# A change to a kernel

A Trainium2 kernel in Tile. Each change is traced through the code before it is run; then its result is given, and at the end why.

## The inputs

From the reference program:

~~~python
kernel_name = 'mk_seq_postln_d1_jaxref_r8_9871b7'
_drawn_inputs = setup_inputs
def setup_inputs(seed: int=0):
    np.random.seed(seed)
    _w = jnp.asarray
    def _L0_attn_setup():
        import jax, jax.numpy as jnp
        import numpy as np
        N_LAYER = 12
        N_HEAD = 16
        N_EMBD = 128
        key = jax.random.key(seed)
        k0, k1, k2 = jax.random.split(key, 3)
        B, T, C = (4, 256, N_EMBD)
        inputs_embeds = jax.random.normal(k0, (B, T, C), dtype=jnp.float32)
        Wqkv = jax.random.normal(k1, (N_LAYER, 3 * C, C), dtype=jnp.float32) * 0.0002
        bqkv = jnp.zeros((N_LAYER, 3 * C), dtype=jnp.float32)
        Wproj = jax.random.normal(k2, (N_LAYER, C, C), dtype=jnp.float32) * 0.0002
        bproj = jnp.zeros((N_LAYER, C), dtype=jnp.float32)
        return {'inputs_embeds': inputs_embeds, 'Wqkv': Wqkv, 'bqkv': bqkv, 'Wproj': Wproj, 'bproj': bproj}
    _L0_attn_in = _L0_attn_setup()
    def _L0_ffn_setup():
        import jax, jax.numpy as jnp
        import numpy as np
        DIM = 128
        HIDDEN = 384
        SCALE = 1.0 / 127.0
        def _dequant(w_int, dtype):
            return w_int.astype(dtype) * jnp.asarray(SCALE, dtype)
        key = jax.random.key(seed)
        k_x, k_g, k_u, k_d = jax.random.split(key, 4)
        x = jax.random.normal(k_x, (4, 256, DIM), dtype=jnp.float32)
        w_gate = jax.random.randint(k_g, (HIDDEN, DIM), -127, 128, dtype=jnp.int32)
        w_up = jax.random.randint(k_u, (HIDDEN, DIM), -127, 128, dtype=jnp.int32)
        w_down = jax.random.randint(k_d, (DIM, HIDDEN), -127, 128, dtype=jnp.int32)
        return {'x': x, 'w_gate': w_gate, 'w_up': w_up, 'w_down': w_down}
    _L0_ffn_in = _L0_ffn_setup()
    _d = {'L0_attn_inputs_embeds': _L0_attn_in['inputs_embeds'], 'L0_attn_Wqkv': _L0_attn_in['Wqkv'], 'L0_attn_bqkv': _L0_attn_in['bqkv'], 'L0_attn_Wproj': _L0_attn_in['Wproj'], 'L0_attn_bproj': _L0_attn_in['bproj'], 'L0_ffn_w_gate': _L0_ffn_in['w_gate'], 'L0_ffn_w_up': _L0_ffn_in['w_up'], 'L0_ffn_w_down': _L0_ffn_in['w_down']}
    _x0 = _d['L0_attn_inputs_embeds']
    _d['L0_attn_inputs_embeds'] = jax.random.normal(jax.random.fold_in(jax.random.key(seed), 1), (16, 256, 128), dtype=_x0.dtype)
    del _x0
    return _d
def setup_inputs(seed=0):
    import zlib
    import numpy as np
    out = dict(_drawn_inputs(seed))
    spreads = {'L0_attn_bqkv': (0.0, 0.8), 'L0_attn_bproj': (0.0, 0.1)}
    factors = {'L0_attn_Wqkv': 8.0, 'L0_attn_Wproj': 8.0}
    for name, (base, spread) in spreads.items():
        noise = np.random.default_rng([zlib.crc32(name.encode()), seed]).standard_normal(out[name].shape)
        drawn = base * np.exp(spread * noise) if base else spread * noise
        out[name] = jnp.asarray(drawn.astype(out[name].dtype))
    for name, factor in factors.items():
        out[name] = (out[name] * factor).astype(out[name].dtype)
    return out
~~~

## The kernel

This version passes the check below.

~~~python
import math
from contextlib import ExitStack
import concourse.bass as bass
import concourse.tile as tile
from concourse import mybir
from concourse.masks import make_identity
from concourse._compat import with_exitstack
F32 = mybir.dt.float32
F32R = mybir.dt.float32r
BF16 = mybir.dt.bfloat16
I32 = mybir.dt.int32
AF = mybir.ActivationFunctionType
ALU = mybir.AluOpType
AX = mybir.AxisListType
PSUM = bass.MemoryType.PSUM
L = 12
B = 16
T = 256
C = 128
H = 16
D = C // H
NH = 3
PB = 2
NP = B // PB
W = C + 2
QSCALE = 1.0 / 127.0
EPS = 1e-5
WSLOTS = 3
RAW = 3
NB = 2
N = PB * T
K = N // 128
WARM = 20
FOFF = -0.5
FSTEP = 0.225
LSTEP = 0.1
WLEAD = 0.6
TAILW = 0.00015
WINDOW = 30
PE, ACT, DVE, POOL, SP = "pe", "act", "dve", "pool", "sp"
AFTER = {PE: 270, ACT: 160, DVE: 200, POOL: 180, SP: 2000}
TO_PE = 300
class Val:
    def __init__(self, kind=None):
        self.kind, self.slot = kind, None
        self.writers, self.readers, self.ops, self.left = [], [], [], 0
class Op:
    def __init__(self, n, costs, emit, prio):
        self.n, self.costs, self.emit, self.prio = n, costs, emit, prio
        self.end = self.engine = None
        self.deps, self.users, self.vals = set(), [], []
class Plan:
    def __init__(self, slots):
        self.slots, self.ops = slots, []
    def op(self, costs, emit, reads=(), writes=(), prio=0.0):
        o = Op(len(self.ops), costs, emit, prio)
        for v in reads:
            o.deps.update(v.writers)
        for v in writes:
            o.deps.update(v.writers, v.readers)
            v.writers, v.readers = [o], []
        for v in reads:
            if v not in writes:
                v.readers.append(o)
        o.vals = list(dict.fromkeys([*reads, *writes]))
        for v in o.vals:
            if v.kind:
                v.left += 1
                v.ops.append(o)
        for d in o.deps:
            d.users.append(o)
        self.ops.append(o)
    def run(self):
        free = dict.fromkeys(AFTER, 0.0)
        slots = {k: [(0.0, i) for i in range(n)] for k, n in self.slots.items()}
        left = {o: len(o.deps) for o in self.ops}
        for o in reversed(self.ops):
            o.tail = min(o.costs.values()) + 300 + max((u.tail for u in o.users), default=0)
        ready = [o for o in self.ops if not left[o]]
        takes = lambda o: [v for v in o.vals if v.kind and v.slot is None]
        while ready:
            found = []
            for o in ready:
                if any(not slots[v.kind] for v in takes(o)):
                    continue
                held = max((min(slots[v.kind])[0] for v in takes(o)), default=0.0)
                best = None
                for e, c in o.costs.items():
                    t = max(free[e], held)
                    for d in o.deps:
                        wait = TO_PE if e == PE and d.engine in (ACT, DVE, POOL) else 30 if d.engine == e == PE else AFTER[d.engine]
                        t = max(t, d.end + wait)
                    if best is None or t + c < best[1]:
                        best = (t, t + c, e)
                found.append((best, o))
            assert found, "no slot is free"
            first = min(b[0] for b, _ in found)
            (_, end, e), o = min(((b, o) for b, o in found if b[0] <= first + WINDOW), key=lambda x: (x[1].prio - TAILW * x[1].tail, -x[1].tail, x[1].n))
            o.engine, o.end = e, end
            free[e] = end
            ready.remove(o)
            for v in takes(o):
                s = min(slots[v.kind])
                slots[v.kind].remove(s)
                v.slot = s[1]
            o.emit(e)
            for v in o.vals:
                if v.kind:
                    v.left -= 1
                    if not v.left:
                        slots[v.kind].append((max(x.end for x in v.ops) + 200, v.slot))
            for u in o.users:
                left[u] -= 1
                if not left[u]:
                    ready.append(u)
        assert all(o.end is not None for o in self.ops)
        self.span = max(free.values())
def mm32(n=C):
    return 4 * max(n, 96) / 2.4 + 5
def mmr(n):
    return max(107, n / 2.4 + 3)
def act(n, sbuf=False, pointers=0):
    return (94 if sbuf else 51) + 93 * pointers + n / 1.2
def dve(n, fast=False):
    return 69 + n / (1.92 if fast else 0.96)
def pool(n):
    return 147 + 2.1 * n
def flat(t):
    return t.rearrange("p a b -> p (a b)")
@with_exitstack
def linear_attention_ffn_kernel(ctx: ExitStack, tc: tile.TileContext, x, xt, wall, wq0, bias, wg, wu, wd, out):
    nc = tc.nc
    sb = ctx.enter_context(tc.tile_pool(name="sb", bufs=1))
    ps = ctx.enter_context(tc.tile_pool(name="ps", bufs=1, space=PSUM))
    new = lambda name, shape, dt=F32: sb.tile([128, *shape], dt, name=name)
    plan = Plan({"bank": 8, "raw": RAW, "weights": WSLOTS, "parts": WSLOTS})
    banks = [ps.tile([128, 512], F32, name=f"bank{i}") for i in range(8)]
    bank = lambda v: banks[v.slot]
    def copy(e, dst, src):
        if e == ACT:
            nc.scalar.copy(dst, src)
        else:
            (nc.vector if e == DVE else nc.gpsimd).tensor_copy(dst, src)
    def sub(e, dst, a, b):
        (nc.vector if e == DVE else nc.gpsimd).tensor_tensor(dst, a, b, ALU.subtract)
    def mul(e, dst, a, b):
        (nc.vector if e == DVE else nc.gpsimd).tensor_tensor(dst, a, b, ALU.mult)
    zero = new("zero", [128], BF16)
    nc.vector.memset(zero, 0.0)
    for _ in range(WARM):
        nc.tensor.matmul(banks[7][:, :128], zero, zero, start=True, stop=True)
    tst = new("tst", [B, W])
    nc.gpsimd.memset(tst[:, :, C:], 0.0)
    ident = new("ident", [128])
    make_identity(nc, ident)
    nc.vector.tensor_copy(tst[:, :, 0:C], ident.unsqueeze(1).to_broadcast([128, B, C]))
    mhalf = new("mhalf", [K])
    nc.gpsimd.memset(mhalf, -0.5)
    nc.scalar.activation(new("warm", [1]), mhalf[:, 0:1], AF.Silu)
    mask = new("mask", [128])
    nc.gpsimd.memset(mask, 1.0 / math.sqrt(D))
    m3 = mask.rearrange("p (h d) -> p h d", d=D)
    nc.gpsimd.affine_select(m3, m3, pattern=[[-D, H], [0, D]], compare_op=ALU.is_ge, fill=0.0, base=0, channel_multiplier=1)
    nc.gpsimd.affine_select(m3, m3, pattern=[[D, H], [0, D]], compare_op=ALU.is_ge, fill=0.0, base=D - 1, channel_multiplier=-1)
    center = new("center", [128])
    nc.gpsimd.tensor_scalar(center, ident, 1.0, -1.0 / C, ALU.mult, ALU.add)
    centerb = new("centerb", [128], BF16)
    nc.vector.tensor_copy(centerb, center)
    ones = sb.tile([3, C], BF16, name="ones")
    nc.gpsimd.memset(ones, 1.0)
    xts = [new(f"xt{p}", [PB * T]) for p in range(NP)]
    vx = [Val() for _ in range(NP)]
    bcol = new("bcol", [L, 4])
    wq0s = new("wq0s", [C])
    vbias, vwq0 = Val(), Val()
    def load(dst, src, vs, prio, kb=256):
        plan.op({SP: kb * 5}, lambda e: nc.sync.dma_start(dst, src), [], vs, prio)
    qgvs = [new(f"qgv{p}", [PB * W + PB * C]) for p in range(NP)]
    xtoks = [t.rearrange("p (k c) -> p k c", c=C + 1) for t in qgvs]
    vq, vgv = [Val() for _ in range(NP)], [Val() for _ in range(NP)]
    for p in range(NP):
        nc.gpsimd.memset(xtoks[p][:, :, C:], 1.0)
        load(xtoks[p][:, :, 0:C], x[p * 512 : (p + 1) * 512, :].rearrange("(k p) c -> p k c", p=128), [vq[p], vgv[p]], -9 + 0.01 * p)
        load(xts[p], xt[:, p * PB * T : (p + 1) * PB * T], [vx[p]], 2 + 0.01 * p)
    load(bcol, bias, [vbias], -8.995, 20)
    load(wq0s, wq0, [vwq0], -8.98, 60)
    wraw = [new(f"wraw{i}", [4 * C]) for i in range(RAW)]
    whl = [new(f"whl{i}", [2, 4 * C], F32R) for i in range(WSLOTS)]
    wb = [new(f"wb{i}", [3, 2 * C], BF16) for i in range(WSLOTS)]
    wres = [new(f"wres{i}", [2 * C]) for i in range(2)]
    vres = [Val(), Val()]
    wts = []
    def prep_weights(l):
        raw, hl, parts = Val("raw"), Val("weights"), Val("parts")
        wts.append((raw, hl, parts))
        prio = l - WLEAD if l else -9
        plan.op({SP: 1300}, lambda e: nc.sync.dma_start(wraw[raw.slot], wall[l]), [], [raw], prio)
        if l == 0:
            prio = 0
        a = 3 * C if l == 0 else 0
        n = 4 * C - a
        plan.op({ACT: act(n, True), DVE: dve(n, True)}, lambda e: copy(e, whl[hl.slot][:, 0, a:], wraw[raw.slot][:, a:]), [raw], [hl], prio)
        plan.op({POOL: pool(n)}, lambda e: sub(e, whl[hl.slot][:, 1, a:], wraw[raw.slot][:, a:], whl[hl.slot][:, 0, a:].bitcast(F32)), [raw], [hl], prio)
        if l == 0:
            return
        src = lambda: wraw[raw.slot][:, C : 3 * C]
        part = lambda i: wb[parts.slot][:, i]
        n, r1, r2 = 2 * C, wres[0], wres[1]
        copies, subs = {ACT: act(n, True)}, {POOL: pool(n)}
        plan.op(copies, lambda e: copy(e, part(0), src()), [raw], [parts], prio)
        plan.op(subs, lambda e: sub(e, r1, src(), part(0)), [raw, parts], [vres[0]], prio)
        plan.op(copies, lambda e: copy(e, part(1), r1), [vres[0]], [parts], prio)
        plan.op(subs, lambda e: sub(e, r2, r1, part(1)), [parts, vres[0]], [vres[1]], prio)
        plan.op(copies, lambda e: copy(e, part(2), r2), [vres[1]], [parts], prio)
    thl = [new(f"thl{p}", [2, PB, W], F32R) for p in range(NP)]
    means = new("means", [B])
    g0 = [new(f"g0_{p}", [PB, C]) for p in range(NP)]
    kvs = [new(f"kv{p}", [PB, 2, C]) for p in range(NP)]
    qss = [t[:, : PB * W].rearrange("p (a b) -> p a b", b=W) for t in qgvs]
    gvs = [t[:, PB * W :].rearrange("p (a b) -> p a b", b=C) for t in qgvs]
    yhl = [new(f"yhl{p}", [2, PB * W], F32R) for p in range(NP)]
    named = lambda: [Val() for _ in range(NP)]
    vt, vc, vhi, vlo, vm, vg0, vkv, vyh, vyl = (named() for _ in range(9))
    nmeans, tmeans = new("nmeans", [B]), new("tmeans", [B])
    def prologue(p, prio):
        bs = slice(p * PB, (p + 1) * PB)
        pg, pt = Val("bank"), Val("bank")
        N = C + 1
        def gram(e):
            for b in range(PB):
                for k in range(2):
                    xk = xtoks[p][:, 2 * b + k, :]
                    nc.tensor.matmul(bank(pg)[:, b * N : (b + 1) * N], xk[:, 0:C], xk, start=(k == 0), stop=(k == 1))
        plan.op({PE: 4 * mm32(N)}, gram, [vq[p], vgv[p]], [pg], prio)
        vn = Val()
        sums = lambda: bank(pg)[:, : PB * N].rearrange("p (b n) -> p b n", n=N)[:, :, C]
        plan.op({DVE: 75}, lambda e: nc.vector.tensor_scalar(means[:, bs], sums(), 1.0 / T, None, ALU.mult), [pg], [vm[p]], prio)
        plan.op({DVE: 75}, lambda e: nc.vector.tensor_scalar(tmeans[:, bs], sums(), -1.0, None, ALU.mult), [pg], [vn], prio)
        plan.op({DVE: 75}, lambda e: nc.vector.tensor_copy(tst[:, bs, C], means[:, bs]), [vm[p]], [vc[p]], prio)
        def rows(e):
            for b in range(PB):
                nc.tensor.transpose(bank(pt)[:, b * C : (b + 1) * C], means[:, p * PB + b : p * PB + b + 1].to_broadcast([128, 128]), ident)
        plan.op({PE: 2 * 109}, rows, [vm[p]], [pt], prio)
        mrow = kvs[p].rearrange("p a b c -> p (a b) c")
        plan.op({ACT: act(256), DVE: dve(256)}, lambda e: copy(e, flat(mrow[:, 0:PB, :]), bank(pt)[:, : PB * C]), [pt], [vkv[p]], prio)
        def less_mean(e):
            for b in range(PB):
                nc.vector.scalar_tensor_tensor(
                    g0[p][:, b, :], mrow[:, b, :], tmeans[:, p * PB + b : p * PB + b + 1], bank(pg)[:, b * N : b * N + C], ALU.mult, ALU.add)
        plan.op({DVE: 2 * (dve(C) + 61)}, less_mean, [vkv[p], vn, pg], [vg0[p]], prio)
    def center_tokens(p, prio):
        bs = slice(p * PB, (p + 1) * PB)
        x3 = xts[p].rearrange("p (b t) -> p b t", t=T)
        vn = Val()
        plan.op({POOL: 150}, lambda e: nc.gpsimd.tensor_scalar(nmeans[:, bs], means[:, bs], -1.0, 0.0, ALU.mult, ALU.add), [vm[p]], [vn], prio)
        for b in range(PB):
            plan.op({ACT: act(T, True, 1)}, lambda e, b=b: nc.scalar.activation(
                x3[:, b, :], x3[:, b, :], AF.Identity, bias=nmeans[:, p * PB + b : p * PB + b + 1]), [vn], [vx[p]], prio)
    kb, vb, vbb, qc = new("kb", [B]), new("vb", [B]), new("vbb", [B, 32]), new("qc", [B])
    vkb, vvb, vvc, vqc = (Val() for _ in range(4))
    cs, cr, csum = new("cs", [3, B], BF16), [new(f"cr{i}", [B]) for i in range(2)], new("csum", [2, B])
    vcs, vcr = Val(), Val()
    def offsets(l, prio):
        raw, _, parts = wts[l]
        pc = Val("bank")
        c = tst[:, :, C]
        step = lambda cost, f, reads, writes: plan.op({DVE: cost}, f, reads, writes, prio)
        if l == 0:
            def mm(e):
                for s in range(3):
                    nc.tensor.matmul(bank(pc)[:, s * B : (s + 1) * B], wraw[raw.slot][:, s * C : (s + 1) * C], c, start=True, stop=True)
            plan.op({PE: 3 * 214}, mm, [raw, *vc], [pc], prio)
            src = lambda s: bank(pc)[:, s * B : (s + 1) * B]
            step(133, lambda e: nc.vector.tensor_scalar(qc, src(0), bcol[:, 0, 0:1], None, ALU.add), [pc, vbias], [vqc])
            k, v, sums = (lambda: src(1)), (lambda: src(2)), pc
        else:
            step(75, lambda e: nc.vector.tensor_copy(cs[:, 2], c), vc, [vcs])
            step(75, lambda e: nc.vector.tensor_tensor(cr[0], c, cs[:, 2], ALU.subtract), [*vc, vcs], [vcr])
            step(75, lambda e: nc.vector.tensor_copy(cs[:, 1], cr[0]), [vcr], [vcs])
            step(75, lambda e: nc.vector.tensor_tensor(cr[1], cr[0], cs[:, 1], ALU.subtract), [vcs], [vcr])
            step(75, lambda e: nc.vector.tensor_copy(cs[:, 0], cr[1]), [vcr], [vcs])
            def mm(e):
                for s in range(2):
                    for i in range(3):
                        nc.tensor.matmul(bank(pc)[:, s * 3 * B : (s * 3 + 3 - i) * B], wb[parts.slot][:, i, s * C : (s + 1) * C], flat(cs[:, i:, :]), start=(i == 0), stop=(i == 2))
            plan.op({PE: 6 * 27}, mm, [parts, vcs], [pc], prio)
            sums = Val()
            step(dve(6 * B), lambda e: nc.vector.tensor_reduce(
                csum, bank(pc)[:, : 6 * B].rearrange("p (s i b) -> p s b i", i=3, b=B), AX.X, ALU.add), [pc], [sums])
            k, v = (lambda: csum[:, 0]), (lambda: csum[:, 1])
        step(133, lambda e: nc.vector.tensor_scalar(vb, v(), bcol[:, l, 2:3], None, ALU.add), [sums, vbias], [vvc])
        step(133, lambda e: nc.vector.tensor_scalar(kb, k(), bcol[:, l, 1:2], float(T), ALU.add, ALU.mult), [sums, vbias], [vkb])
        step(dve(32 * B), lambda e: nc.vector.transpose(flat(vbb), vb.unsqueeze(2).to_broadcast([128, B, 32])), [vvc], [vvb])
        step(133, lambda e: nc.vector.tensor_scalar(c, c, bcol[:, l, 3:4], None, ALU.add), [vbias, *vhi], vc)
    def layer(l, p, prio):
        raw, whv, _ = wts[l]
        bs = slice(p * PB, (p + 1) * PB)
        hl = lambda i, s, n=1: whl[whv.slot][:, i, s * C : (s + n) * C]
        hi, lo, ts = thl[p][:, 0], thl[p][:, 1], flat(tst[:, bs, :])
        kv, qs, gv, yh, yl = kvs[p], qss[p], gvs[p], yhl[p][:, 0], yhl[p][:, 1]
        if l == 0:
            def fill(e):
                nc.gpsimd.memset(qs[:, :, C:], 0.0)
                nc.gpsimd.tensor_copy(qs[:, :, C], qc[:, bs])
            plan.op({POOL: 300}, fill, [vqc], [vq[p]], prio)
            plan.op({ACT: act(256, True), DVE: dve(256, True)}, lambda e: copy(e, qs[:, :, 0:C], wq0s.unsqueeze(1).to_broadcast([128, PB, C])), [vwq0], [vq[p]], prio)
            tk = lambda b: wraw[raw.slot][:, C : 2 * C]
            tv = lambda b: wraw[raw.slot][:, 2 * C : 3 * C]
            src = [raw]
        else:
            pkv, pq = Val("bank"), Val("bank")
            def mm_kv(e):
                for b in range(PB):
                    o = bank(pkv)[:, b * 2 * C : (b + 1) * 2 * C]
                    nc.tensor.matmul(o, hi[:, b, 0:C], hl(0, 1, 2), start=True, stop=False)
                    nc.tensor.matmul(o, hi[:, b, 0:C], hl(1, 1, 2), start=False, stop=False)
                    nc.tensor.matmul(o, lo[:, b, 0:C], hl(0, 1, 2), start=False, stop=True)
            plan.op({PE: 6 * mmr(256)}, mm_kv, [vhi[p], vlo[p], whv], [pkv], prio)
            plan.op({ACT: act(512), DVE: dve(512)}, lambda e: copy(e, kv.rearrange("p a b c -> p (a b c)"), bank(pkv)), [pkv], [vkv[p]], prio)
            def mm_q(e):
                o = bank(pq)[:, : PB * W]
                nc.tensor.matmul(o, hl(0, 0), flat(hi), start=True, stop=False)
                nc.tensor.matmul(o, hl(0, 0), flat(lo), start=False, stop=False)
                nc.tensor.matmul(o, hl(1, 0), flat(hi), start=False, stop=True)
            plan.op({PE: 3 * mmr(PB * W)}, mm_q, [vhi[p], vlo[p], whv], [pq], prio + 0.3)
            plan.op({ACT: act(PB * W), DVE: dve(PB * W)}, lambda e: copy(e, flat(qs), bank(pq)[:, : PB * W]), [pq], [vq[p]], prio + 0.3)
            plan.op({DVE: 130}, lambda e: nc.vector.tensor_scalar(qs[:, :, C], qs[:, :, C], bcol[:, l, 0:1], None, ALU.add), [vbias], [vq[p]], prio + 0.3)
            tk = lambda b: kv[:, b, 0, :]
            tv = lambda b: kv[:, b, 1, :]
            src = [vkv[p]]
        if l == L - 1:
            plan.op({POOL: pool(PB * C)}, lambda e: nc.gpsimd.tensor_tensor(
                tst[:, bs, 0:C], tst[:, bs, 0:C], ident.unsqueeze(1).to_broadcast([128, PB, C]), ALU.add), [vhi[p], vlo[p]], [vt[p]], prio)
        pgv, pm, py, pw = (Val("bank") for _ in range(4))
        def mm_gv(e):
            for b in range(PB):
                nc.tensor.matmul(bank(pgv)[:, b * C : (b + 1) * C], g0[p][:, b, :], tv(b), start=True, stop=True)
        plan.op({PE: 2 * mm32()}, mm_gv, [vg0[p], *src], [pgv], prio)
        plan.op({ACT: act(256), DVE: dve(256)}, lambda e: copy(e, flat(gv), bank(pgv)[:, : PB * C]), [pgv], [vgv[p]], prio)
        def mm_m(e):
            if l == 0:
                nc.tensor.matmul(bank(pm)[:, : PB * C], tk(0), flat(gv), start=True, stop=True)
            else:
                for b in range(PB):
                    nc.tensor.matmul(bank(pm)[:, b * C : (b + 1) * C], tk(b), gv[:, b, :], start=True, stop=True)
        plan.op({PE: 2 * mm32()}, mm_m, [vgv[p], vvb, vkb, *src], [pm], prio)
        def outer(e):
            for b in range(PB):
                gb = p * PB + b
                nc.vector.scalar_tensor_tensor(
                    gv[:, b, :].rearrange("p (a b) -> p a b", b=32),
                    vbb[:, gb, :].unsqueeze(1).to_broadcast([128, 4, 32]),
                    kb[:, gb : gb + 1],
                    bank(pm)[:, b * C : (b + 1) * C].rearrange("p (a b) -> p a b", b=32),
                    ALU.mult, ALU.add,
                )
        plan.op({DVE: 2 * (dve(C) + 61)}, outer, [pm, vvb, vkb], [vgv[p]], prio)
        plan.op({POOL: pool(PB * C)}, lambda e: mul(e, gv, gv, mask.unsqueeze(1).to_broadcast([128, PB, C])), [], [vgv[p]], prio)
        def mm_y(e):
            for b in range(PB):
                nc.tensor.matmul(bank(py)[:, b * W : (b + 1) * W], gv[:, b, :], qs[:, b, :], start=True, stop=True)
        plan.op({PE: 2 * mm32(W)}, mm_y, [vgv[p], vq[p]], [py], prio)
        plan.op({ACT: act(PB * W), DVE: dve(PB * W)}, lambda e: copy(e, yh, bank(py)[:, : PB * W]), [py], [vyh[p]], prio)
        plan.op({DVE: dve(PB * W)}, lambda e: nc.vector.tensor_tensor(yl, bank(py)[:, : PB * W], yh.bitcast(F32), ALU.subtract), [py, vyh[p]], [vyl[p]], prio)
        def mm_w(e):
            o = bank(pw)[:, : PB * W]
            nc.tensor.matmul(o, hl(1, 3), yh, start=True, stop=False)
            nc.tensor.matmul(o, hl(0, 3), yh, start=False, stop=False)
            nc.tensor.matmul(o, hl(0, 3), yl, start=False, stop=True)
        plan.op({PE: 3 * mmr(PB * W)}, mm_w, [vyh[p], vyl[p], whv], [pw], prio)
        plan.op({DVE: dve(PB * W)}, lambda e: nc.vector.tensor_tensor(ts, bank(pw)[:, : PB * W], ts, ALU.add), [pw], [vt[p], vc[p]], prio)
        if l < L - 1:
            plan.op({ACT: act(PB * W, True)}, lambda e: copy(e, flat(hi), ts), [vt[p], vc[p]], [vhi[p]], prio)
            plan.op({POOL: pool(PB * W)}, lambda e: sub(e, flat(lo), ts, flat(hi).bitcast(F32)), [vt[p], vc[p], vhi[p]], [vlo[p]], prio)
    fw = {n: new(f"wf{n}", [NH * C], F32R) for n in "gud"}
    fi = new("wint", [NH * C], I32)
    vfi, vfw = Val(), {n: Val() for n in "gud"}
    ctxs = []
    for p in range(NP):
        t = {f"{n}{j}": new(f"{n}{j}_{p}", [512], F32R) for n in ("hh", "hl") for j in range(NB)}
        t.update({
            "tt": qgvs[p][:, PB * W : PB * W + 2 * C], "x1": kvs[p].rearrange("p a b c -> p (a b c)"), "sg0": xts[p], "sg1": qgvs[p][:, :512],
            "xh": flat(yhl[p])[:, :512], "xl": thl[p].rearrange("p a b c -> p (a b c)")[:, :512],
            "mv": new(f"mv{p}", [4, 2]), "ve": new(f"ve{p}", [4]), "rs": new(f"rs{p}", [4]), "nb": new(f"nb{p}", [4]), "st": new(f"st{p}", [4, 6]),
            "cr": new(f"crow{p}", [PB]), "cp": new(f"cp{p}", [PB, 3], BF16), "cq": sb.tile([3, PB * C], BF16, name=f"cq{p}"),
        })
        ctxs.append(t)
    def prep_ffn(prio):
        for n, src in (("g", wg), ("u", wu), ("d", wd)):
            load(fi, src, [vfi], prio, 192)
            plan.op({ACT: act(384, True), DVE: dve(384, True)}, lambda e, n=n: copy(e, fw[n], fi), [vfi], [vfw[n]], prio)
    def ffn(p, prio):
        x = xts[p]
        t = lambda n: ctxs[p][n]
        bs = slice(p * PB, (p + 1) * PB)
        chunks = lambda a: a.rearrange("p (k c) -> p k c", c=C)
        v = {n: Val() for n in ("cr", "cp", "cq", "tt", "st", "rs", "nb", "x1", "xh", "xl", "sg0", "sg1", "hh0", "hh1", "hl0", "hl1")}
        def op(costs, emit, reads, writes):
            plan.op(costs, emit, reads, writes, prio)
        def norm(src, centred):
            xs, rows = t("x1"), lambda: bank(src)
            cut = lambda a, k: a[:, k * C : (k + 1) * C]
            def stats(e):
                if e == ACT:
                    for k in range(K):
                        nc.scalar.activation(cut(xs, k), cut(rows(), k), AF.Square, scale=1 / math.sqrt(C), accum_out=t("mv")[:, k, 1:2])
                else:
                    for k in range(K):
                        nc.vector.bn_stats(t("st")[:, k, :], cut(rows(), k))
                    for k in range(K):
                        nc.vector.bn_aggr(t("mv")[:, k, :], t("st")[:, k, :])
            costs = {DVE: K * (dve(C) + 70)}
            if centred:
                costs[ACT] = K * (act(C) + 93)
            op(costs, stats, [src], [v["st"], v["x1"]])
            def rstd(e):
                nc.gpsimd.tensor_scalar(t("ve"), t("mv")[:, :, 1], 1.0, EPS, ALU.mult, ALU.add)
                nc.gpsimd.tensor_tensor(t("rs"), t("ve"), mhalf, ALU.pow)
            op({POOL: 1220}, rstd, [v["st"]], [v["rs"]])
            def scale(e):
                if centred and e == DVE:
                    nc.vector.tensor_tensor(chunks(xs), chunks(rows()), t("rs").unsqueeze(2).to_broadcast([128, K, C]), ALU.mult)
                    return
                for k in range(K):
                    d, r, rs = cut(xs, k), cut(rows(), k), t("rs")[:, k : k + 1]
                    if centred:
                        nc.scalar.activation(d, r, AF.Copy, scale=rs)
                    elif e == DVE:
                        nc.vector.tensor_scalar(d, r, t("mv")[:, k, 0:1], rs, ALU.subtract, ALU.mult)
                    else:
                        nc.scalar.activation(d, r, AF.Identity, bias=t("nb")[:, k : k + 1], scale=rs)
            if centred:
                costs = {DVE: dve(N), ACT: K * act(C, False, 1)}
            else:
                op({DVE: 75}, lambda e: nc.vector.scalar_tensor_tensor(t("nb"), t("mv")[:, :, 0], -1.0, t("rs"), ALU.mult, ALU.mult), [v["rs"], v["st"]], [v["nb"]])
                costs = {DVE: K * 319, ACT: K * act(C, False, 2)}
            op(costs, scale, [src, v["rs"], v["st"], v["nb"]], [v["x1"]])
        ptt, pc, pr, px, pd, po = (Val("bank") for _ in range(6))
        def tr_t(e):
            for b in range(PB):
                nc.tensor.matmul(bank(ptt)[:, b * C : (b + 1) * C], tst[:, p * PB + b, 0:C], center, start=True, stop=True)
        op({PE: PB * mm32()}, tr_t, [vt[p]], [ptt])
        op({ACT: act(PB * C), DVE: dve(PB * C)}, lambda e: copy(e, t("tt"), bank(ptt)[:, : PB * C]), [ptt], [v["tt"]])
        small = {DVE: 72, POOL: 150}
        eng = lambda e: nc.vector if e == DVE else nc.gpsimd
        op(small, lambda e: eng(e).tensor_tensor(t("cr"), tst[:, bs, C], means[:, bs], ALU.add), [vc[p], vm[p]], [v["cr"]])
        for i in range(3):
            op(small, lambda e, i=i: eng(e).tensor_copy(t("cp")[:, :, i], t("cr")), [v["cr"]], [v["cp"]])
            if i < 2:
                op(small, lambda e, i=i: eng(e).tensor_tensor(t("cr"), t("cr"), t("cp")[:, :, i], ALU.subtract), [v["cp"]], [v["cr"]])
        def tr_c(e):
            for b in range(PB):
                nc.tensor.matmul(bank(pc)[:3, b * C : (b + 1) * C], t("cp")[:, b, :], centerb, start=True, stop=True)
        op({PE: PB * 56}, tr_c, [v["cp"]], [pc])
        op({ACT: act(PB * C), DVE: dve(PB * C)}, lambda e: copy(e, t("cq"), bank(pc)[:3, : PB * C]), [pc], [v["cq"]])
        def mm_r(e):
            rows = chunks(t("cq")).unsqueeze(2).to_broadcast([3, PB, 2, C])
            nc.tensor.matmul(bank(pr), ones, rows, start=True, stop=False)
            for k in range(K):
                nc.tensor.matmul(bank(pr)[:, k * C : (k + 1) * C], x[:, k * 128 : (k + 1) * 128], t("tt")[:, (k // 2) * C : (k // 2 + 1) * C], start=False, stop=(k == K - 1))
        op({PE: K * mm32() + mmr(N)}, mm_r, [vx[p], v["tt"], v["cq"]], [pr])
        norm(pr, True)
        def tr_x(e):
            for k in range(K):
                nc.tensor.transpose(bank(px)[:, k * 128 : (k + 1) * 128], t("x1")[:, k * C : (k + 1) * C], ident)
        op({PE: K * 109}, tr_x, [v["x1"]], [px])
        op({DVE: dve(N)}, lambda e: copy(e, t("x1"), bank(px)), [px], [v["x1"]])
        op({ACT: act(N, True), DVE: dve(N, True)}, lambda e: copy(e, t("xh"), t("x1")), [v["x1"]], [v["xh"]])
        op({DVE: dve(N), POOL: pool(N)}, lambda e: sub(e, t("xl"), t("x1"), t("xh").bitcast(F32)), [v["x1"], v["xh"]], [v["xl"]])
        for n in range(NH):
            sg, hh, hlo = f"sg{n % 2}", f"hh{n % NB}", f"hl{n % NB}"
            pgate, pup = Val("bank"), Val("bank")
            for key, o in (("g", pgate), ("u", pup)):
                def mm_x(e, key=key, o=o, n=n):
                    ws = fw[key][:, n * C : (n + 1) * C]
                    nc.tensor.matmul(bank(o), ws, t("xh"), start=True, stop=False)
                    nc.tensor.matmul(bank(o), ws, t("xl"), start=False, stop=True)
                op({PE: 2 * mmr(N)}, mm_x, [v["xh"], v["xl"], vfw[key]], [o])
            op({ACT: act(N)}, lambda e, sg=sg, o=pgate: nc.scalar.activation(t(sg), bank(o), AF.Silu, scale=QSCALE), [pgate], [v[sg]])
            op({DVE: dve(N)}, lambda e, sg=sg, o=pup: nc.vector.tensor_tensor(t(sg), bank(o), t(sg), ALU.mult), [pup], [v[sg]])
            op({ACT: act(N, True), DVE: dve(N, True)}, lambda e, sg=sg, hh=hh: copy(e, t(hh), t(sg)), [v[sg]], [v[hh]])
            op({POOL: pool(N), DVE: dve(N)}, lambda e, sg=sg, hh=hh, hlo=hlo: sub(e, t(hlo), t(sg), t(hh).bitcast(F32)), [v[sg], v[hh]], [v[hlo]])
            def mm_d(e, n=n, hh=hh, hlo=hlo):
                ws = fw["d"][:, n * C : (n + 1) * C]
                nc.tensor.matmul(bank(pd), ws, t(hh), start=(n == 0), stop=False)
                nc.tensor.matmul(bank(pd), ws, t(hlo), start=False, stop=(n == NH - 1))
            op({PE: 2 * mmr(N)}, mm_d, [v[hh], v[hlo], vfw["d"]], [pd])
        op({DVE: dve(N)}, lambda e: nc.vector.scalar_tensor_tensor(t("sg0"), bank(pd), QSCALE * QSCALE, t("x1"), ALU.mult, ALU.add), [pd, v["x1"]], [v["sg0"]])
        def tr_o(e):
            for k in range(K):
                nc.tensor.transpose(bank(po)[:, k * C : (k + 1) * C], t("sg0")[:, k * 128 : (k + 1) * 128], ident)
        op({PE: K * 109}, tr_o, [v["sg0"]], [po])
        norm(po, False)
        r0 = p * N
        op({SP: 2.6 * N}, lambda e: nc.sync.dma_start(out[r0 : r0 + N, :].rearrange("(k p) c -> p k c", p=128), chunks(t("x1"))), [v["x1"]], [])
    prep_weights(0)
    for p in range(NP):
        prologue(p, -1)
    for l in range(L):
        if l + 1 < L:
            prep_weights(l + 1)
        offsets(l, l - 0.1)
        for p in range(NP):
            layer(l, p, l + (LSTEP * p if l == L - 1 else 0))
        if l < NP:
            center_tokens(l, l + 2)
    prep_ffn(L - 2)
    for p in range(NP):
        ffn(p, L + FOFF + FSTEP * p)
    with tc.manual_schedule():
        plan.run()
def kernel(**inputs):
    import numpy as np
    import concourse.bacc as bacc
    from concourse.bass_utils import run_bass_kernel_spmd
    a = {k: np.asarray(v) for k, v in inputs.items()}
    x = a["L0_attn_inputs_embeds"]
    wqkv, wproj = a["L0_attn_Wqkv"], a["L0_attn_Wproj"]
    wall = np.concatenate([wqkv.transpose(0, 2, 1), wproj.transpose(0, 2, 1)], axis=2)
    bias = np.concatenate([a["L0_attn_bqkv"].reshape(L, 3, C), a["L0_attn_bproj"].reshape(L, 1, C)], axis=1)
    arrays = {
        "x": x.reshape(B * T, C),
        "xt": x.transpose(2, 0, 1).reshape(C, B * T),
        "wall": wall,
        "wq0": wqkv[0, :C],
        "bias": bias.transpose(2, 0, 1),
        "wg": a["L0_ffn_w_gate"].T,
        "wu": a["L0_ffn_w_up"].T,
        "wd": a["L0_ffn_w_down"].T.reshape(NH, C, C).transpose(1, 0, 2).reshape(C, NH * C),
    }
    arrays = {k: np.ascontiguousarray(v) for k, v in arrays.items()}
    nc = bacc.Bacc("TRN2", target_bir_lowering=False, num_devices=1)
    args = [nc.dram_tensor(k, v.shape, mybir.dt.from_np(v.dtype), kind="ExternalInput").ap() for k, v in arrays.items()]
    args.append(nc.dram_tensor("out", (B * T, C), F32, kind="ExternalOutput").ap())
    with tile.TileContext(nc) as tc:
        linear_attention_ffn_kernel(tc, *args)
    r = run_bass_kernel_spmd(nc, [arrays], core_ids=[0])
    return r.results[0]["out"].reshape(B, T, C)
~~~

## The check

Each version is built for the chip and then run in the instruction-level simulator with its race detector on. The run must end, and the outputs must be finite and agree with the reference within bounds. A version can fail by a data race, a semaphore race, a deadlock, NaN or inf, wrong values, a read of memory that it has not written, or a refusal by the build. The simulator fills memory that was never written with NaN and refuses most reads of bytes that still belong to an earlier tile. Tile gives a tile its slot at its first write; tiles of one tag take their slots in the order in which the code first writes them, while other ready work may be reordered; a deadlock over slots is found when the kernel is built. The race detector takes semaphore waits and drains, with what follows from them, as order. Queue order serves between TensorE's matmuls and transposes, except in the row-tile case below; on another engine it does not order a compute instruction's write after an earlier compute instruction's read, whatever the distance. It also counts as data races, when nothing orders them, two engines on one PSUM bank and 32-partition quadrant, reads included; two matmuls from different row tiles of one tiling mode into one bank and quadrant; and two Pool instructions in which different Q7 cores both read or both write the same 16 partitions, the cores being counted from each operand's start partition. A wait on an engine's compute instruction covers its earlier compute instructions. Most reads of SBUF or PSUM bytes last written under another tensor's name are refused, padding included.

## Change 1, to the kernel above

~~~diff
--- before.py
+++ after.py
@@ -162,10 +162,11 @@
     m3 = mask.rearrange("p (h d) -> p h d", d=D)
     nc.gpsimd.affine_select(m3, m3, pattern=[[-D, H], [0, D]], compare_op=ALU.is_ge, fill=0.0, base=0, channel_multiplier=1)
     nc.gpsimd.affine_select(m3, m3, pattern=[[D, H], [0, D]], compare_op=ALU.is_ge, fill=0.0, base=D - 1, channel_multiplier=-1)
-    center = new("center", [128])
+    identb = new("identb", [128], BF16)
+    nc.vector.tensor_copy(identb, ident)
+    center, centerr = new("center", [128]), new("centerr", [128], F32R)
     nc.gpsimd.tensor_scalar(center, ident, 1.0, -1.0 / C, ALU.mult, ALU.add)
-    centerb = new("centerb", [128], BF16)
-    nc.vector.tensor_copy(centerb, center)
+    nc.vector.tensor_copy(centerr, center)
     ones = sb.tile([3, C], BF16, name="ones")
     nc.gpsimd.memset(ones, 1.0)
     xts = [new(f"xt{p}", [PB * T]) for p in range(NP)]
@@ -189,6 +190,7 @@
     wb = [new(f"wb{i}", [3, 2 * C], BF16) for i in range(WSLOTS)]
     wres = [new(f"wres{i}", [2 * C]) for i in range(2)]
     vres = [Val(), Val()]
+    wmean = new("wmean", [1])
     wts = []
     def prep_weights(l):
         raw, hl, parts = Val("raw"), Val("weights"), Val("parts")
@@ -197,6 +199,13 @@
         plan.op({SP: 1300}, lambda e: nc.sync.dma_start(wraw[raw.slot], wall[l]), [], [raw], prio)
         if l == 0:
             prio = 0
+        if l == L - 1:
+            def less_mean(e):
+                wp = wraw[raw.slot][:, 3 * C :]
+                nc.vector.tensor_reduce(wmean, wp, AX.X, ALU.add)
+                nc.vector.tensor_scalar(wmean, wmean, -1.0 / C, None, ALU.mult)
+                nc.vector.tensor_scalar(wp, wp, wmean, None, ALU.add)
+            plan.op({DVE: 500}, less_mean, [], [raw], prio)
         a = 3 * C if l == 0 else 0
         n = 4 * C - a
         plan.op({ACT: act(n, True), DVE: dve(n, True)}, lambda e: copy(e, whl[hl.slot][:, 0, a:], wraw[raw.slot][:, a:]), [raw], [hl], prio)
@@ -291,7 +300,14 @@
         step(133, lambda e: nc.vector.tensor_scalar(vb, v(), bcol[:, l, 2:3], None, ALU.add), [sums, vbias], [vvc])
         step(133, lambda e: nc.vector.tensor_scalar(kb, k(), bcol[:, l, 1:2], float(T), ALU.add, ALU.mult), [sums, vbias], [vkb])
         step(dve(32 * B), lambda e: nc.vector.transpose(flat(vbb), vb.unsqueeze(2).to_broadcast([128, B, 32])), [vvc], [vvb])
-        step(133, lambda e: nc.vector.tensor_scalar(c, c, bcol[:, l, 3:4], None, ALU.add), [vbias, *vhi], vc)
+        if l < L - 1:
+            step(133, lambda e: nc.vector.tensor_scalar(c, c, bcol[:, l, 3:4], None, ALU.add), [vbias, *vhi], vc)
+    mb, vmb = new("mb", [B]), Val()
+    def shares(prio):
+        pc = Val("bank")
+        plan.op({DVE: 133}, lambda e: nc.vector.tensor_scalar(mb, means, bcol[:, L - 1, 3:4], None, ALU.add), [vbias, *vm], [vmb], prio)
+        plan.op({PE: 214}, lambda e: nc.tensor.matmul(bank(pc)[:, :B], center, mb, start=True, stop=True), [vmb], [pc], prio)
+        plan.op({DVE: 133}, lambda e: nc.vector.tensor_copy(mb, bank(pc)[:, :B]), [pc], [vmb], prio)
     def layer(l, p, prio):
         raw, whv, _ = wts[l]
         bs = slice(p * PB, (p + 1) * PB)
@@ -329,8 +345,10 @@
             tv = lambda b: kv[:, b, 1, :]
             src = [vkv[p]]
         if l == L - 1:
-            plan.op({POOL: pool(PB * C)}, lambda e: nc.gpsimd.tensor_tensor(
-                tst[:, bs, 0:C], tst[:, bs, 0:C], ident.unsqueeze(1).to_broadcast([128, PB, C]), ALU.add), [vhi[p], vlo[p]], [vt[p]], prio)
+            def rest(e):
+                nc.gpsimd.tensor_copy(tst[:, bs, 0:C], center.unsqueeze(1).to_broadcast([128, PB, C]))
+                nc.gpsimd.tensor_copy(tst[:, bs, C], mb[:, bs])
+            plan.op({POOL: pool(PB * C)}, rest, [vhi[p], vlo[p], vmb], [vt[p], vc[p]], prio)
         pgv, pm, py, pw = (Val("bank") for _ in range(4))
         def mm_gv(e):
             for b in range(PB):
@@ -366,8 +384,11 @@
             o = bank(pw)[:, : PB * W]
             nc.tensor.matmul(o, hl(1, 3), yh, start=True, stop=False)
             nc.tensor.matmul(o, hl(0, 3), yh, start=False, stop=False)
-            nc.tensor.matmul(o, hl(0, 3), yl, start=False, stop=True)
-        plan.op({PE: 3 * mmr(PB * W)}, mm_w, [vyh[p], vyl[p], whv], [pw], prio)
+            nc.tensor.matmul(o, hl(0, 3), yl, start=False, stop=(l < L - 1))
+            if l == L - 1:
+                nc.tensor.matmul(o, centerr, flat(hi), start=False, stop=False)
+                nc.tensor.matmul(o, centerr, flat(lo), start=False, stop=True)
+        plan.op({PE: (3 if l < L - 1 else 5) * mmr(PB * W)}, mm_w, [vyh[p], vyl[p], vhi[p], vlo[p], whv], [pw], prio)
         plan.op({DVE: dve(PB * W)}, lambda e: nc.vector.tensor_tensor(ts, bank(pw)[:, : PB * W], ts, ALU.add), [pw], [vt[p], vc[p]], prio)
         if l < L - 1:
             plan.op({ACT: act(PB * W, True)}, lambda e: copy(e, flat(hi), ts), [vt[p], vc[p]], [vhi[p]], prio)
@@ -438,19 +459,19 @@
         ptt, pc, pr, px, pd, po = (Val("bank") for _ in range(6))
         def tr_t(e):
             for b in range(PB):
-                nc.tensor.matmul(bank(ptt)[:, b * C : (b + 1) * C], tst[:, p * PB + b, 0:C], center, start=True, stop=True)
-        op({PE: PB * mm32()}, tr_t, [vt[p]], [ptt])
+                nc.tensor.transpose(bank(ptt)[:, b * C : (b + 1) * C], tst[:, p * PB + b, 0:C], ident)
+        op({PE: 2 * 109}, tr_t, [vt[p]], [ptt])
         op({ACT: act(PB * C), DVE: dve(PB * C)}, lambda e: copy(e, t("tt"), bank(ptt)[:, : PB * C]), [ptt], [v["tt"]])
         small = {DVE: 72, POOL: 150}
-        eng = lambda e: nc.vector if e == DVE else nc.gpsimd
-        op(small, lambda e: eng(e).tensor_tensor(t("cr"), tst[:, bs, C], means[:, bs], ALU.add), [vc[p], vm[p]], [v["cr"]])
+        c, vr = tst[:, bs, C], vc[p]
         for i in range(3):
-            op(small, lambda e, i=i: eng(e).tensor_copy(t("cp")[:, :, i], t("cr")), [v["cr"]], [v["cp"]])
+            op(small, lambda e, i=i, c=c: copy(e, t("cp")[:, :, i], c), [vr], [v["cp"]])
             if i < 2:
-                op(small, lambda e, i=i: eng(e).tensor_tensor(t("cr"), t("cr"), t("cp")[:, :, i], ALU.subtract), [v["cp"]], [v["cr"]])
+                op(small, lambda e, i=i, c=c: sub(e, t("cr"), c, t("cp")[:, :, i]), [vr, v["cp"]], [v["cr"]])
+            c, vr = t("cr"), v["cr"]
         def tr_c(e):
             for b in range(PB):
-                nc.tensor.matmul(bank(pc)[:3, b * C : (b + 1) * C], t("cp")[:, b, :], centerb, start=True, stop=True)
+                nc.tensor.matmul(bank(pc)[:3, b * C : (b + 1) * C], t("cp")[:, b, :], identb, start=True, stop=True)
         op({PE: PB * 56}, tr_c, [v["cp"]], [pc])
         op({ACT: act(PB * C), DVE: dve(PB * C)}, lambda e: copy(e, t("cq"), bank(pc)[:3, : PB * C]), [pc], [v["cq"]])
         def mm_r(e):
@@ -504,6 +525,7 @@
             layer(l, p, l + (LSTEP * p if l == L - 1 else 0))
         if l < NP:
             center_tokens(l, l + 2)
+    shares(L - 4)
     prep_ffn(L - 2)
     for p in range(NP):
         ffn(p, L + FOFF + FSTEP * p)
~~~

### Trace

1. Hunks in diff order.
 - Constants: `centerb` goes; `identb` (BF16 [128,128]) and `centerr` (F32R [128,128]) come, both written by `nc.vector.tensor_copy`.
 - `wmean` [128,1] is new.
 - `prep_weights(11)`: a DVE op `less_mean` rewrites `wraw[raw.slot][:, 384:512]` in place.
 - `offsets`: the addition of `bcol[:, l, 3:4]` to `c` is skipped at l = 11.
 - New `mb` [128,16], `vmb`, and `shares(prio)`: two DVE ops, one PE op, one bank.
 - `layer(11)`: Pool op `rest` overwrites `tst[:, bs, 0:C]` and `tst[:, bs, C]`; it reads `center` and `mb`.
 - `mm_w`: two extra matmuls at l = 11, with `vhi`, `vlo` added to the reads.
 - `ffn`: `tr_t` becomes a transpose, the `cr`/`cp` chain starts from `tst[:, bs, C]`, and `tr_c` uses `identb`.
 - Driver: `shares(L - 4)` is called between the layer loop and `prep_ffn`.

2. Constants. `ident` is written by `make_identity` before `identb` reads it. `center` is written by `nc.gpsimd.tensor_scalar` before `centerr` copies it. Its values are 127/128 and -1/128, so rounding to F32R or to BF16 loses nothing. Growth is 256 + 512 + 4 + 64 bytes, less 256 for `centerb`: 580 bytes per partition before padding, too small for a sum.

3. `less_mean` at l = 11. The op is recorded with reads `[]` and writes `[raw]`, so `o.deps.update(v.writers, v.readers)` gives it the load of `wall[11]`. It becomes the only writer of `raw`, and the following `copy` and `sub` into `whl` carry `[raw]` as a read, so they follow it.
 Does it average the right axis? `wall` holds `wproj.transpose(0, 2, 1)`, with input channels on partitions and output channels along the free axis. Adding -sum/128 per row removes the mean over output channels, which is what multiplying the projection by the centring matrix does. The reduction runs along the free axis, which the Trainium skill's VectorE page allows. `wmean` is written before its two reads. Columns C to 3C, used for `wb`, are untouched. This closes.

4. The algebra of the last layer. Before the change, `tst + I` was centred in `tr_t`, and c + mean was centred in `tr_c`. Now `tst` is set to `center`, and `pw` gains center·hi + center·lo, so the matrix part becomes center(I + T) plus the centred projection. Column C should receive center·c from `pw` and center(mean + bproj) from `mb`. `hi` holds c before the layer-11 bias; `offsets(11)` no longer adds it and `mb` is to supply it. The pad column stays zero. The formula matches, provided that `mb` holds its final value when `rest` reads it.

5. `mm_w` at l = 11. Five matmuls go to one bank: `hl(1, 3)` has start=True, the third has `stop=(l < L - 1)`, which is False, and the fifth has stop=True. All operands are F32R, and 260 columns fit in 512. Recording `vhi` and `vlo` as reads also adds dependencies at l < 11. The writers of hi at layer l come from layer l-1, and the new hi copy is recorded afterwards, so no cycle arises here.

6. Who writes `mb`, and when, relative to `rest`? The read is `nc.gpsimd.tensor_copy(tst[:, bs, C], mb[:, bs])`, recorded by `plan.op({POOL: pool(PB * C)}, rest, [vhi[p], vlo[p], vmb], [vt[p], vc[p]], prio)`.
 The only writers of `mb` are in `shares`: the `tensor_scalar(mb, means, ...)` and the `tensor_copy(mb, bank(pc)[:, :B])`.
 `Plan.op` fixes dependencies when an op is recorded: `for v in reads: o.deps.update(v.writers)`. A writer recorded later is not in the list.
 Recording order, by hand:
 - l = 0: `prep_weights(1)`, `offsets(0, ...)`, eight `layer(0, p)`. No `rest`, since `l == L - 1` is false.
 - l = 5: likewise, with `prep_weights(6)`.
 - l = 11: `offsets(11, ...)`, then `layer(11, 0)` to `layer(11, 7)`. Each records `rest`. At that moment `vmb.writers` is `[]`, so `vmb` gives no dependency. As `v not in writes`, each `rest` is appended to `vmb.readers`, which ends with eight ops.
 - After the loop, at four spaces of indentation: `shares(L - 4)`.

7. Could the priority 8 of `shares` place it before `rest`, whose priority is 11 to 11.7? The first op of `shares` has `[vmb]` in writes, so `o.deps.update(v.writers, v.readers)` gives it all eight `rest` ops as dependencies. `run` starts with `ready = [o for o in self.ops if not left[o]]`, and `left` counts those eight. An op enters `ready` only when `left[u]` reaches 0, which happens after each dependency's `o.emit(e)`. So all eight `rest` are emitted before the first write of `mb`, whatever the priorities. The planner has turned the intended write-then-read into a read followed by a write.
 Emission happens in `with tc.manual_schedule(): plan.run()`, so the instruction order given to the builder is the plan's: the copy from `mb` first, its writes later. No earlier line initialises `mb`; `new("mb", [B])` only names the tile. A tile gets its slot at its first write, and these reads come ahead of it. Even if the address were already fixed, the 64 bytes per partition have no writer under that name.

8. Where would the bytes go? Into `tst[:, bs, C]`; `ts = pw + ts` keeps them, `cp` splits them, `tr_c` and `mm_r` spread them to every token of the batch. With memory filled by NaN, an unrefused read would reach every output row. The later `shares` ops write values that nothing reads afterwards. Does this deadlock? No: the dependencies are acyclic, since `rest` waits on nothing from `shares`, so the planner finishes.

9. Remaining places. `rest` follows every old reader of `c`: `offsets(11)` recorded its reads of `vc` earlier, and `rest` writes `vc[p]`. `tr_t` is an fp32 transpose by `ident` into an fp32 bank, within 256 columns. In the `cp` loop, i = 0 reads `tst` column C under `vc[p]`, and i = 1 and 2 read `t("cr")` under `v["cr"]`; `c=c` binds each trip, and the `sub` writing `cr` comes after the copy that reads it. `tr_c` takes BF16 on both sides and writes 3 partitions. `shares` uses fp32 `center` and `mb` for one matmul of 16 columns. None of these fails.

10. Weighing. One fault is found, certain on every schedule: all eight `rest` ops read `mb` before any write to it. It is met at the read itself, ahead of any NaN in an output, and ahead of any comparison of values. Recording `shares` after the layers makes the order inescapable. The forecast is a read of memory that was never written; NaN on the way is the second possibility, if that read is not refused as such.

Verdict before the run: it reads memory that it has not written, or goes out of bounds (chance of passing: 3 in 100).

### Result

The version read memory that it had not written, or went out of bounds.

~~~text
RuntimeError: Attempt to read data for sbuf tensor mb_196 (id: 89) accessed memory that's uninitialized
~~~

## Trying a fix

Steps 6 and 7 found this: `mb_196` is `mb`, read by `rest` before `shares` writes it. The late call `shares(L - 4)` sets it off. Its ops must be recorded after `prologue` and before any `rest`; moving the call there supplies the missing dependency.

~~~diff
--- before.py
+++ after.py
@@ -518,4 +518,5 @@
     for p in range(NP):
         prologue(p, -1)
+    shares(L - 4)
     for l in range(L):
         if l + 1 < L:
@@ -526,5 +527,4 @@
         if l < NP:
             center_tokens(l, l + 2)
-    shares(L - 4)
     prep_ffn(L - 2)
     for p in range(NP):
~~~

All eight `rest` ops now find the final `tensor_copy` into `mb` in `vmb.writers`. `shares` itself needs only `vbias` and `vm`, both recorded earlier, so no cycle arises. It takes one of eight banks and frees it after one copy that needs no other. The change in recording order can alter ties in the plan. The remaining risk is a wrong value in the centred last layer, whose algebra closes on paper. Chance of passing: 90 in 100.

The patched version passed the check.

The run confirms that `mb` is written before it is read and that the centred last layer agrees with the reference in the simulator; the patched version was not run on a chip. The patch cures the fault by moving one call. It keeps the whole change and adds only the order that `rest` needs. `center_tokens` reads `means` under `vm`, also recorded earlier, and needs no mending. No run tested the other hunks alone.

## Why change 1 failed

The rule comes from `Plan.op`: a read waits for the writers recorded so far, and a write recorded later waits for the readers already listed. Before the change, the offset and the mean that `ffn` added came through `vc` and `vm`, whose first writers `prologue` records before any layer.

A chip would be harmed too (not run): by the code, whatever `mb` held goes into `tst[:, bs, C]` and through `mm_r` into every token of the batch.

The trace in hindsight. Steps 6 and 7 decided it. Step 8 is false in "write values that nothing reads afterwards": the matmul in `shares` reads the first value of `mb`, and the closing `tensor_copy` reads the bank; only the final value of `mb` goes unread. This does not touch the cause. The result settles the doubt in step 10: the read is refused as uninitialized before NaN is reported. The pass of the patched version supports steps 3, 4, 5 and 9 in the simulator, where no second fault showed.

To carry over. When a change adds a buffer to a planner that takes dependencies from the writers recorded so far, check that the producer is recorded before its consumers; a lower priority number cannot reverse that order.
